# A change to a kernel

A Trainium2 kernel in raw Bass. Each change is traced through the code before it is run; then its result is given, and at the end why.

## The inputs

From the reference program:

~~~python
kernel_name = 'mk_xattn_ffn_d2_seqx_r8_94a3f3'
~~~

The reference program's inputs, by name, type and shape:

~~~text
x: float32 [8, 128, 256]
ctx_512: float32 [8, 128, 64]
L0_xattn_Wq: float32 [256, 256]
L0_xattn_Wkv_expand: float32 [512, 64]
L0_xattn_Wout: float32 [256, 256]
L0_ffn_w_gate_router: float32 [8, 256]
L0_ffn_w_gate_proj: float32 [8, 96, 256]
L0_ffn_w_up_proj: float32 [8, 96, 256]
L0_ffn_w_down_proj: float32 [8, 256, 96]
L1_ffn_w_up_q: int32 [1024, 256]
L1_ffn_w_up_scale: float32 [1024, 4]
L1_ffn_b_up: float32 [1024]
L1_ffn_w_up_lora_a: float32 [256, 16]
L1_ffn_w_up_lora_b: float32 [16, 1024]
L1_ffn_w_down_q: int32 [256, 1024]
L1_ffn_w_down_scale: float32 [256, 16]
L1_ffn_b_down: float32 [256]
L1_ffn_w_down_lora_a: float32 [1024, 16]
L1_ffn_w_down_lora_b: float32 [16, 256]
~~~

## The kernel

This version passes the check below. Parts that the changes do not touch are left out, as marked.

~~~python
from contextlib import ExitStack
import concourse.bass as bass
from concourse import mybir
F32 = mybir.dt.float32
BF16 = mybir.dt.bfloat16
I32 = mybir.dt.int32
U32 = mybir.dt.uint32
ALU = mybir.AluOpType
ACT = mybir.ActivationFunctionType
AX_X = mybir.AxisListType.X
P = 128
D = 256
DC = D // P
L = 64
NH0, HD0 = 16, 16
NH1, KV1, HD1 = 32, 8, 8
G1 = NH1 // KV1
E, F = 8, 96
FT = E * F // P
H = 1024
HT = H // P
R = 16
BLOCK = 64
W0 = NH0 * (HD0 + 1)
W1 = NH1 * (HD1 + 1)
EPS = 1e-5
MASKED = -1e30
TERMS = 6
Q_PARTS = {"h": (0, 3), "m": (3, 5), "l": (5, 6)}
LAG = {"P": 0,
       "A": 0,
       "M": 1,
       "K": 1,
       "B": 2,
       "F": 2,
       "G": 3}
DEPTH = max(LAG.values())
class Uses:
    def __init__(self, order, banks, rows):
        self.order, self.banks, self.rows = order, banks, rows
    def active(self, key, t):
        return 0 <= t - LAG[key[0]] < self.rows
    def bank(self, key):
        return self.order.index(key) % self.banks
    def before(self, key, t, bank=None):
        mine = [k for k in self.order if bank is None or self.bank(k) == bank]
        if not isinstance(t, int):
            return self.before(key, DEPTH, bank) + (t - DEPTH) * len(mine)
        n = sum(self.active(k, u) for u in range(t) for k in mine)
        return n + sum(self.active(k, t) for k in mine if self.order.index(k) < self.order.index(key))
    def at_start(self, t, bank):
        mine = [k for k in self.order if self.bank(k) == bank]
        if not isinstance(t, int):
            return self.at_start(DEPTH, bank) + (t - DEPTH) * len(mine)
        return sum(self.active(k, u) for u in range(t) for k in mine)
def build(nc, x, ctx, wq, wkv, wout, wr, wg, wu, wd, upq, ups, bup, upa, upb, dnq, dns, bdn, dna, dnb, out):
    ROWS = x.shape[0]
    N0, N1 = NH0 // 4, NH1 // 4
    NPT = 4
    work = Uses([("M", "xt"), ("B", "kt"), ("M", "rt"), ("P", "ct"), ("M", "gu", 0), ("P", "kv"), ("P", "xt"), ("M", "gu", 1),
                 ("P", "q"), ("P", "kt", 0), ("P", "kt", 1), ("M", "gu", 2), ("P", "qt", 0), ("P", "qt", 1), ("M", "wt"),
                 ("M", "wb", 0), ("M", "wb", 1), ("M", "dn"), ("F", "xt"), ("F", "up", 0), ("F", "up", 1)], 2, ROWS)
    near = Uses([("B", "qt", 0), ("B", "qt", 1)] + [("B", "nat", k) for k in range(N1)] + [("B", "mt")]
                + [("A", "nat", k) for k in range(N0)] + [("A", "mt"), ("A", "at"), ("A", "out")], 2, ROWS)
    far = Uses([("B", "s", k) for k in range(N1)] + [("A", "s", k) for k in range(N0)], 2, ROWS)
    with ExitStack() as stack:
        def sb(name, shape, dt=F32):
            return stack.enter_context(nc.sbuf_tensor(name, shape, dt))
        def psum(name, shape, dt=F32):
            return stack.enter_context(nc.psum_tensor(name, shape, dt))
        def sem(name):
            return stack.enter_context(nc.semaphore(name))
        def sems(name, n=2):
            return [sem(f"{name}{k}") for k in range(n)]
# ... lines 75 to 100 left out
        expert = sb("expert", [P, E])
        minus_one = sb("minus_one", [P, 1])
# ... lines 103 to 106 left out
        kexp0 = sb("kexp0", [P, NH0, P], BF16)
        qres0 = sb("qres0", [P, D])
        qexp0 = sb("qexp0", [P, NH0, P], BF16)
# ... lines 110 to 112 left out
        va0 = sb("va0", [P, NH0, HD0 + 1])
# ... lines 114 to 120 left out
        mexp = {s: sb(f"mexp{s}", [P, G1, P], BF16) for s in "AB"}
# ... lines 122 to 141 left out
        wexp = sb("wexp", [P, P], BF16)
# ... lines 143 to 150 left out
        qexp1 = sb("qexp1", [P, NH1, L], BF16)
        cinb = sb("cinb", [P, L])
        kres1 = sb("kres1", [P, L])
        kexp1 = sb("kexp1", [P, KV1, L], BF16)
        kz1 = sb("kz1", [P, KV1, P], BF16)
        va1 = sb("va1", [P, KV1, HD1 + 1])
        qt1 = sb("qt1", [P, NH1 // 2, P], BF16)
# ... lines 158 to 168 left out
        ld_kv, ld_q, ld_out, ld_moe, ld_down, ld_lora, ld_ffn = (sem(f"ld_{n}") for n in
                                                                 ("kv", "q", "out", "moe", "down", "lora", "ffn"))
        stored = sem("stored")
        pool_set, ident_ready, const_ready, zeroed_ready = sem("pool_set"), sem("ident_ready"), sem("const_ready"), sem("zeroed_ready")
        lora_mm, lora_copied = sem("lora_mm"), sem("lora_copied")
        deq_tmp, deq_ready = sem("deq_tmp"), sem("deq_ready")
        work.full, work.read, work.ps = sem("work_full"), sems("work_read"), ps_work
        near.full, near.read, near.ps = sem("near_full"), sems("near_read"), ps_near
        far.full, exp_ready, pv_done = sem("far_full"), sem("exp_ready"), sem("pv_done")
        ln_var, ln_pool, ln_rstd, xhat_ready = ({s: sem(f"{n}{s}") for s in norms} for n in
                                                ("ln_var", "ln_pool", "ln_rstd", "xhat_ready"))
        v0_ready, kh0_ready, km0_ready, kexp0_ready = sem("v0_ready"), sem("kh0_ready"), sem("km0_ready"), sem("kexp0_ready")
        v1_ready, kh1_ready, kres1_ready, km1_ready, kexp1_ready = (sem(n) for n in (
            "v1_ready", "kh1_ready", "kres1_ready", "km1_ready", "kexp1_ready"))
        qh0_ready, qm0_ready, qexp0_ready = sem("qh0_ready"), sem("qm0_ready"), sem("qexp0_ready")
        qh1_ready, qres1_ready, qm1_ready, qexp1_ready = sem("qh1_ready"), sem("qres1_ready"), sem("qm1_ready"), sem("qexp1_ready")
        mhigh_ready, mexp_ready, ao_ready = ({s: sem(f"{n}{s}") for s in "AB"} for n in ("mhigh_ready", "mexp_ready", "ao_ready"))
        x3_ready, xb_ready = sem("x3_ready"), sem("xb_ready")
        down_full, xo_ready = sem("down_full"), sem("xo_ready")
        gap_ready, egap_ready, idx_ready, wexp_ready = sem("gap_ready"), sem("egap_ready"), sem("idx_ready"), sem("wexp_ready")
        share_step = sem("share_step")
        th_ready, sg_ready, hid_ready = sem("th_ready"), sem("sg_ready"), sem("hid_ready")
        vstep = {s: sem(f"vstep{s}") for s in LAG}
        block = stack.enter_context(nc.Block())
        LD_FFN = 16 * 10
        VSTEPS = {"P": 1, "A": 2, "M": 3, "K": 0, "B": 2, "F": 0, "G": 0}
        LORA_BODY = [0, 0, 0, 0, 1, 1, 1, 1]
        N_CONST, N_ZEROED, N_LORA, SHARE_STEPS = 7, 11 + E, 8, 9
        def wait_at_least(eng, s, count):
            if not isinstance(count, int) or count > 0:
                eng.wait_ge(s, count)
        def detach(eng):
            eng.nop(nofuse=True)
        def bank(ring, key):
            return ring.ps[ring.bank(key)]
        def read_sem(ring, key):
            return ring.read[ring.bank(key)]
        def wait_free(eng, ring, key, t):
            wait_at_least(eng, read_sem(ring, key), ring.before(key, t, ring.bank(key)))
        def wait_full(eng, ring, key, t):
            eng.wait_ge(ring.full, ring.before(key, t) + 1)
        def wait_read(eng, ring, key, t):
            eng.wait_ge(read_sem(ring, key), ring.before(key, t, ring.bank(key)) + 1)
        def row_of(stage, t):
            return t - LAG[stage]
        def has_row(stage, t):
            return not isinstance(t, int) or 0 <= row_of(stage, t) < ROWS
        def pipeline(eng, body):
            for t in range(DEPTH):
                body(t)
            with eng.Fori(DEPTH, ROWS) as t:
                body(t)
            for t in range(ROWS, ROWS + DEPTH):
                body(t)
        def heads(ap, hd):
            return ap.rearrange("p (h d) -> p h d", d=hd)
        def slots(exp, hd):
            return exp[:, :, 0:TERMS * hd].rearrange("p h (s d) -> p h s d", d=hd)
        def repeated(ap, n, hd):
            return ap.rearrange("p (h s d) -> p h s d", s=1, d=hd).broadcast_to([P, ap.shape[1] // hd, n, hd])
        def dram_row(ap, r):
            return ap[bass.ds(r, 1), :, :].rearrange("a t c -> t (a c)")
        @block.sync
        def _(sp):
            def weights():
                sp.dma_start(wout_sb[:], wout.rearrange("(c p) n -> p c n", p=P)).then_inc(ld_out, 16)
                sp.dma_start(wr_sb[:], wr.rearrange("(c p) n -> p c n", p=P)).then_inc(ld_moe, 16)
                sp.dma_start(wg_sb[:], wg.rearrange("(c p) n -> p c n", p=P)).then_inc(ld_moe, 16)
                sp.dma_start(wu_sb[:], wu.rearrange("(c p) n -> p c n", p=P)).then_inc(ld_moe, 16)
                sp.dma_start(wd_sb[:], wd.rearrange("(c p) n -> p c n", p=P)).then_inc(ld_down, 16)
                for c in range(DC):
                    for half in range(2):
                        sp.dma_start(ups_sb[half * BLOCK:(half + 1) * BLOCK, c, :],
                                     ups[2 * c + half:2 * c + half + 1, :].broadcast_to([BLOCK, H])).then_inc(ld_ffn, 16)
                for half in range(2):
                    sp.dma_start(dns_sb[half * BLOCK:(half + 1) * BLOCK, :, :],
                                 dns.rearrange("(c a) n -> a c n", a=2)[half:half + 1, :, :].broadcast_to([BLOCK, HT, D])).then_inc(ld_ffn, 16)
                sp.dma_start(upq_sb[:], upq.rearrange("(c p) n -> p c n", p=P)).then_inc(ld_ffn, 16)
                sp.dma_start(dnq_sb[:], dnq.rearrange("(c p) n -> p c n", p=P)).then_inc(ld_ffn, 16)
                sp.dma_start(bup_sb[:], bup).then_inc(ld_ffn, 16)
                sp.dma_start(bdn_sb[:], bdn.broadcast_to([P, D])).then_inc(ld_ffn, 16)
            def body(t):
                if has_row("P", t):
                    r = row_of("P", t)
                    if not isinstance(t, int) or t > 0:
                        sp.wait_ge(v0_ready, r)
                        sp.wait_ge(xhat_ready["P"], r)
                    sp.dma_start(cin[:], dram_row(ctx, r)).then_inc(c_in, 16)
                    sp.dma_start(xin[:], dram_row(x, r)).then_inc(x_in, 16)
                if isinstance(t, int) and t == 0:
                    sp.dma_start(wkv_sb[:], wkv).then_inc(ld_kv, 16)
                    sp.dma_start(wq_sb[:], wq.rearrange("(c p) n -> p c n", p=P)).then_inc(ld_q, 16)
                if has_row("A", t):
                    r = row_of("A", t)
                    if not isinstance(t, int) or r > 0:
                        sp.wait_ge(ln_var["A"], r)
                    sp.dma_start(xres[:], dram_row(x, r)).then_inc(xres_in, 16)
                if isinstance(t, int) and t == 0:
                    weights()
                if has_row("K", t):
                    r = row_of("K", t)
                    if not isinstance(t, int) or r > 0:
                        sp.wait_ge(kexp1_ready, r)
                        sp.wait_ge(v1_ready, r)
                    sp.dma_start(cinb[:], dram_row(ctx, r)).then_inc(cinb_in, 16)
                if has_row("G", t):
                    r = row_of("G", t)
                    sp.wait_ge(xo_ready, r + 1)
                    sp.dma_start(dram_row(out, r), xo[:]).then_inc(stored, 16)
            pipeline(sp, body)
            sp.wait_ge(stored, 16 * ROWS)
        @block.gpsimd
        def _(pool):
            g = nc.gpsimd
            def zero(tensors):
                for t in tensors:
                    g.memset(t[:], 0.0).then_inc(pool_set, 1)
            def fill(t, value, pattern, base, cm, op=ALU.not_equal, ready=const_ready):
                g.affine_select(out=t, in_=t, compare_op=op, fill=value, base=base, pattern=pattern,
                                channel_multiplier=cm).then_inc(ready, 1)
# ... lines 289 to 328 left out
            def values(t):
# ... lines 330 to 334 left out
                detach(pool)
                g.tensor_copy(va1[:, :, 0:HD1], heads(cinb[:], HD1)).then_inc(v1_ready, 1)
            def hidden_weighed(t, k):
                if not has_row("M", t):
# ... lines 339 to 342 left out
            def router_weights(t):
# ... lines 344 to 347 left out
                def step(ins):
                    nonlocal done
                    done += 1
                    ins.then_inc(share_step, 1)
                    pool.wait_ge(share_step, SHARE_STEPS * r + done)
# ... lines 353 to 360 left out
                detach(pool)
                step(g.tensor_scalar(w2nd[:], expert[:], idxf[:, 1:2], p12[:, 1:2], ALU.is_equal, ALU.mult))
                step(g.tensor_tensor(wtok[:], w1st[:], w2nd[:], ALU.add))
                detach(pool)
                step(g.tensor_copy(wexp[:, 0:E], wtok[:]))
                step(g.tensor_tensor(wres[:], wtok[:], wexp[:, 0:E], ALU.subtract))
                detach(pool)
                step(g.tensor_copy(wexp[:, E:2 * E], wres[:]))
                g.tensor_tensor(wexp[:, 2 * E:3 * E], wres[:], wexp[:, E:2 * E], ALU.subtract).then_inc(wexp_ready, 1)
                assert done == SHARE_STEPS
            def body(t):
                layernorm_rstd("P", t)
                if isinstance(t, int) and t == 0:
                    constants()
                    pool.wait_ge(zeroed_ready, N_ZEROED)
                router_weights(t)
                key_parts(t)
                for k in range(FT // 2):
                    hidden_weighed(t, k)
                layernorm_rstd("B", t)
                if has_row("B", t):
                    if isinstance(t, int):
                        pool.wait_ge(ld_ffn, LD_FFN)
                    g.tensor_tensor(xb[:], x3[:], bdn_sb[:], ALU.add).then_inc(xb_ready, 1)
                values(t)
                layernorm_rstd("M", t)
                layernorm_rstd("A", t)
            pipeline(pool, body)
        @block.scalar
        def _(act):
            a = nc.scalar
            act.dma_start(upa_sb[:], upa).then_inc(ld_lora, 16)
            act.dma_start(upb_sb[:], upb).then_inc(ld_lora, 16)
            act.dma_start(dna_sb[:], dna).then_inc(ld_lora, 16)
            act.dma_start(dnb_sb[:], dnb).then_inc(ld_lora, 16)
            def copy_lora(t, b):
                if isinstance(t, int) and t == LORA_BODY[b]:
                    act.wait_ge(lora_mm, b + 1)
                    if b < N_LORA // 2:
                        a.activation(upw[:, b // 2, (b % 2) * 512:(b % 2 + 1) * 512], ps_lora[:], ACT.Copy).then_inc(lora_copied, 1)
                    else:
                        c = 2 * b - N_LORA
                        a.activation(dnw[:, c:c + 2, :], heads(ps_lora[:], D), ACT.Copy).then_inc(lora_copied, 1)
            def exps(s, t, k):
                if not has_row(s, t):
                    return
                key = (s, "s", k)
                n = far.before(key, t)
                act.wait_ge(far.full, n + 1)
                wait_at_least(act, pv_done, n - NPT + 1)
                a.activation(pt[far.order.index(key) % NPT][:], heads(ps_far[far.bank(key)][:], P), ACT.Exp,
                             scale=float(HD0 if s == "A" else HD1) ** -0.5).then_inc(exp_ready, 1)
            def copy_tiles(ring, key, dst, t):
                if has_row(key[0], t):
                    wait_full(act, ring, key, t)
                    a.activation(dst, heads(bank(ring, key)[:].bitcast(BF16), P), ACT.Copy).then_inc(read_sem(ring, key), 1)
            def transposed(ring, key, dst, t, n=DC):
                if has_row(key[0], t):
                    wait_full(act, ring, key, t)
                    a.activation(dst, heads(bank(ring, key)[:, 0:n * P], P), ACT.Copy).then_inc(read_sem(ring, key), 1)
            def keys_k(t):
                if has_row("K", t):
                    act.wait_ge(cinb_in, 16 * (row_of("K", t) + 1))
                    if has_row("B", t):
                        wait_full(act, work, ("B", "kt"), t)
                    a.activation(slots(kexp1, HD1)[:, :, 1:6:2, :], repeated(cinb[:], 3, HD1), ACT.Copy).then_inc(kh1_ready, 1)
            def keys_p(t):
                if has_row("P", t):
                    key = ("P", "kv")
                    wait_full(act, work, key, t)
                    kv = bank(work, key)
                    a.activation(slots(kexp0, HD0)[:, :, 1:6:2, :], repeated(kv[:, 0:D], 3, HD0), ACT.Copy).then_inc(kh0_ready, 1)
                    wait_at_least(act, ao_ready["A"], row_of("P", t))
                    a.activation(va0[:, :, 0:HD0], heads(kv[:, D:2 * D], HD0), ACT.Copy).then_inc(v0_ready, 1)
            def keys_p_middle(t):
                if has_row("P", t):
                    wait_read(act, work, ("P", "kv"), t)
                    a.activation(slots(kexp0, HD0)[:, :, 2:5:2, :], repeated(kres[:], 2, HD0), ACT.Copy).then_inc(km0_ready, 1)
            def queries_p(t):
                if has_row("P", t):
                    wait_full(act, work, ("P", "q"), t)
                    a.activation(slots(qexp0, HD0)[:, :, 0:3, :], repeated(bank(work, ("P", "q"))[:, 0:D], 3, HD0), ACT.Copy).then_inc(qh0_ready, 1)
            def queries_p_middle(t):
                if has_row("P", t):
                    wait_read(act, work, ("P", "q"), t)
                    a.activation(slots(qexp0, HD0)[:, :, 3:5, :], repeated(qres0[:], 2, HD0), ACT.Copy).then_inc(qm0_ready, 1)
            def queries_m(t):
                if has_row("M", t):
                    act.wait_ge(xhat_ready["M"], row_of("M", t) + 1)
                    a.activation(slots(qexp1, HD1)[:, :, 0:3, :], repeated(xhat["M"][:], 3, HD1), ACT.Copy).then_inc(qh1_ready, 1)
            def queries_m_middle(t):
                if has_row("M", t):
                    act.wait_ge(qres1_ready, row_of("M", t) + 1)
                    a.activation(slots(qexp1, HD1)[:, :, 3:5, :], repeated(qres1[:], 2, HD1), ACT.Copy).then_inc(qm1_ready, 1)
            def tanh(t, k):
                if has_row("M", t):
                    wait_full(act, work, ("M", "gu", k), t)
                    a.activation(th[:, 2 * k:2 * k + 2, :], heads(bank(work, ("M", "gu", k))[:, 0:2 * P], P), ACT.Tanh, scale=0.5).then_inc(th_ready, 1)
            def softmax_of_two(t):
                if has_row("M", t):
                    act.wait_ge(gap_ready, row_of("M", t) + 1)
                    a.activation(egap[:], gap[:], ACT.Exp).then_inc(egap_ready, 1)
            def relu(t, k):
                if has_row("F", t):
                    if isinstance(t, int):
                        act.wait_ge(ld_ffn, LD_FFN)
                    key = ("F", "up", k)
                    wait_full(act, work, key, t)
                    for n in range(4):
                        h = 4 * k + n
                        last = a.activation(hft[:, h, :], bank(work, key)[:, n * P:(n + 1) * P], ACT.Relu, bias=bup_sb[:, h:h + 1])
                    last.then_inc(read_sem(work, key), 1)
            def spread_weights(t, k):
                if has_row("M", t):
                    key = ("M", "wb", k)
                    n = 4 if k == 0 else FT - 4
                    wait_full(act, work, key, t)
                    a.activation(wb[:, 4 * k:4 * k + n, :], heads(bank(work, key)[:, 0:n * P], P), ACT.Copy).then_inc(read_sem(work, key), 1)
            def body(t):
                transposed(work, ("M", "xt"), xht1[:], t)
                copy_tiles(near, ("B", "qt", 1), qt1[:, 8:16, :], t)
                softmax_of_two(t)
                keys_k(t)
                tanh(t, 0)
                copy_lora(t, 0)
                keys_p(t)
                transposed(work, ("P", "xt"), xht0[:], t)
                keys_p_middle(t)
                copy_lora(t, 1)
                tanh(t, 1)
                queries_p(t)
                queries_p_middle(t)
                copy_lora(t, 2)
                copy_tiles(work, ("P", "kt", 1), kt0[:, 8:16, :], t)
                copy_lora(t, 3)
                tanh(t, 2)
                exps("B", t, 0)
                exps("B", t, 1)
                copy_tiles(work, ("P", "qt", 1), qt0[:, 8:16, :], t)
                copy_lora(t, 4)
                for k in range(2, 5):
                    exps("B", t, k)
                spread_weights(t, 0)
                exps("B", t, 5)
                spread_weights(t, 1)
                exps("B", t, 6)
                exps("B", t, 7)
                copy_lora(t, 5)
                exps("A", t, 0)
                exps("A", t, 1)
                exps("A", t, 2)
                transposed(work, ("F", "xt"), xht3[:], t)
                exps("A", t, 3)
                queries_m(t)
                relu(t, 0)
                queries_m_middle(t)
                copy_lora(t, 6)
                transposed(near, ("A", "at"), aot[:], t)
                relu(t, 1)
                copy_lora(t, 7)
            act.wait_ge(zeroed_ready, N_ZEROED)
            pipeline(act, body)
        @block.vector
        def _(dve):
            v = nc.vector
            now, steps = {}, {}
            def done(s, ins):
                steps[s] += 1
                ins.then_inc(vstep[s], 1)
                dve.wait_ge(vstep[s], VSTEPS[s] * row_of(s, now["t"]) + steps[s])
            def stats_of(s, src):
                done(s, v.bn_stats(stats[s][:], src[:]))
                detach(dve)
                v.bn_aggr(mv[s][:], stats[s][:]).then_inc(ln_var[s], 1)
            def normalise(s, t, src):
                dve.wait_ge(ln_rstd[s], row_of(s, t) + 1)
                v.tensor_scalar(xhat[s][:], src[:], mv[s][:, 0:1], rstd[s][:], ALU.subtract, ALU.mult).then_inc(xhat_ready[s], 1)
            def copy_transposes(ring, key, dst, t):
                if has_row(key[0], t):
                    wait_full(dve, ring, key, t)
                    v.tensor_copy(dst, heads(bank(ring, key)[:].bitcast(BF16), P)).then_inc(read_sem(ring, key), 1)
            def maximum(s, t, k):
                if not has_row(s, t):
                    return
                key = (s, "nat", k)
                wait_full(dve, near, key, t)
                src = bank(near, key)[:]
                if s == "B":
                    u, j = k // 2, 2 * (k % 2)
                    src = src.rearrange("p (j g k) -> p j g k", j=2, g=2)
                    dst = nmax[s][:, j:j + 2, 2 * u:2 * u + 2]
                else:
                    src = src.rearrange("p (j k) -> p j k", j=4)
                    dst = nmax[s][:, :, k]
                v.tensor_reduce(dst, src, AX_X, ALU.max, negate=True).then_inc(read_sem(near, key), 1)
            def maximum_parts(s, t):
                if not has_row(s, t):
                    return
                groups = KV1 if s == "B" else N0
                for k in range(2):
                    wait_read(dve, near, (s, "nat", (N1 if s == "B" else N0) - 1 - k), t)
                m = mexp[s]
                r = row_of(s, t)
# ... lines 564 to 567 left out
            def copy_maxima(s, t):
                if has_row(s, t):
                    key = (s, "mt")
                    wait_full(dve, near, key, t)
                    v.tensor_copy(mt[s][:], bank(near, key)[:, 0:2 * P].bitcast(BF16)).then_inc(read_sem(near, key), 1)
            def attended(s, t):
                nh, hd = (NH1, HD1) if s == "B" else (NH0, HD0)
# ... lines 575 to 579 left out
            def norm_p(t):
                if has_row("P", t):
                    dve.wait_ge(x_in, 16 * (row_of("P", t) + 1))
                    stats_of("P", xin)
            def router(t):
                if not has_row("M", t):
                    return
                key = ("M", "rt")
                wait_full(dve, work, key, t)
                v.tensor_copy(score[:], bank(work, key)[:, 0:E]).then_inc(read_sem(work, key), 1)
            def top_two(t):
                if not has_row("M", t):
                    return
                wait_read(dve, work, ("M", "rt"), t)
                detach(dve)
                done("M", v.max(top8[:], score[:]))
                v.tensor_tensor(gap[:], top8[:, 1:2], top8[:, 0:1], ALU.subtract).then_inc(gap_ready, 1)
                detach(dve)
                done("M", v.max_index(idx8[:], top8[:], score[:]))
                v.tensor_copy(idxf[:], idx8[:, 0:2]).then_inc(idx_ready, 1)
            def hidden(t, k):
                if not has_row("M", t):
                    return
                key = ("M", "gu", k)
                n = (FT // 2) * row_of("M", t) + k + 1
                two = slice(2 * k, 2 * k + 2)
                dve.wait_ge(th_ready, n)
                v.scalar_tensor_tensor(sg[:, two, :], th[:, two, :], 1.0, heads(bank(work, key)[:, 0:2 * P], P), ALU.add, ALU.mult).then_inc(sg_ready, 1)
                dve.wait_ge(sg_ready, n)
                v.tensor_tensor(su[:, two, :], sg[:, two, :], heads(bank(work, key)[:, 2 * P:4 * P], P), ALU.mult).then_inc(read_sem(work, key), 1)
            def keys_p(t):
                if has_row("P", t):
                    key = ("P", "kv")
                    dve.wait_ge(kh0_ready, row_of("P", t) + 1)
                    dve.wait_ge(v0_ready, row_of("P", t) + 1)
                    v.tensor_tensor(heads(kres[:], HD0), heads(bank(work, key)[:, 0:D], HD0),
                                    slots(kexp0, HD0)[:, :, 1, :], ALU.subtract).then_inc(read_sem(work, key), 1)
            def low_part(s, t, exp, hd, res, slot, middle, ready):
                if has_row(s, t):
                    dve.wait_ge(middle, row_of(s, t) + 1)
                    x = slots(exp, hd)
                    v.tensor_tensor(x[:, :, slot, :], heads(res[:], hd), x[:, :, 4, :], ALU.subtract).then_inc(ready, 1)
            def queries_p(t):
                if has_row("P", t):
                    key = ("P", "q")
                    dve.wait_ge(qh0_ready, row_of("P", t) + 1)
                    v.tensor_tensor(heads(qres0[:], HD0), heads(bank(work, key)[:, 0:D], HD0), slots(qexp0, HD0)[:, :, 0, :],
                                    ALU.subtract).then_inc(read_sem(work, key), 1)
            def keys_b(t):
                if has_row("B", t):
                    key = ("B", "kt")
                    wait_full(dve, work, key, t)
                    tiles = heads(bank(work, key)[:, 0:2 * P].bitcast(BF16), P)
                    for half in range(2):
                        rows = slice(half * L, (half + 1) * L)
                        last = v.tensor_copy(kz1[rows, half::2, :], tiles[rows])
                    last.then_inc(read_sem(work, key), 1)
            def end_a(t):
                if has_row("A", t):
                    key = ("A", "out")
                    wait_full(dve, near, key, t)
                    dve.wait_ge(xres_in, 16 * (row_of("A", t) + 1))
                    v.tensor_tensor(x1[:], xres[:], bank(near, key)[:, 0:D], ALU.add).then_inc(read_sem(near, key), 1)
                    wait_read(dve, near, key, t)
                    stats_of("A", x1)
            def end_m(t):
                if not has_row("M", t):
                    return
                key = ("M", "dn")
# ... lines 649 to 652 left out
            def norm_m(t):
                if not has_row("M", t):
                    return
                r = row_of("M", t)
# ... lines 657 to 660 left out
                    last = v.tensor_scalar(dst[:, :, :, g, :], src[:, :, g, :, :], mv["M"][:, 0:1], rstd["M"][:], ALU.subtract, ALU.mult)
                last.then_inc(xhat_ready["M"], 1)
                dve.wait_ge(xhat_ready["M"], r + 1)
                dve.wait_ge(qh1_ready, r + 1)
                v.tensor_tensor(heads(qres1[:], HD1), heads(xhat["M"][:], HD1), slots(qexp1, HD1)[:, :, 0, :],
                                ALU.subtract).then_inc(qres1_ready, 1)
            def dequantise(t, at, w, q, s, step):
                if not isinstance(t, int) or t != at:
                    return
                if step == 0:
                    dve.wait_ge(ld_ffn, LD_FFN)
                    v.scalar_tensor_tensor(s[:], q[:], -7.5, s[:], ALU.add, ALU.mult).then_inc(deq_tmp, 1)
                else:
                    dve.wait_ge(deq_tmp, 2)
                    dve.wait_ge(lora_copied, N_LORA // 2 if w is upw else N_LORA)
                    v.tensor_tensor(w[:], w[:], s[:], ALU.add).then_inc(deq_ready, 1)
            for t in [kexp0, qexp0, mexp["A"], mexp["B"], kexp1, kz1, qexp1, wexp]:
                v.memset(t[:], 0.0).then_inc(zeroed_ready, 1)
            v.memset(minus_one[:], -1.0).then_inc(zeroed_ready, 1)
            for t in [va0, va1]:
                v.memset(t[:], 1.0).then_inc(zeroed_ready, 1)
            for e in range(E):
                v.memset(expert[:, e:e + 1], float(e)).then_inc(zeroed_ready, 1)
            dve.wait_ge(zeroed_ready, N_ZEROED)
            def body(t):
                now["t"] = t
                steps.update({s: 0 for s in LAG})
                norm_p(t)
                keys_b(t)
                copy_transposes(near, ("B", "qt", 0), qt1[:, 0:8, :], t)
                router(t)
                if has_row("P", t):
                    key = ("P", "ct")
                    wait_full(dve, work, key, t)
                    v.tensor_copy(ct[:], bank(work, key)[0:L, 0:P]).then_inc(read_sem(work, key), 1)
                top_two(t)
                if has_row("P", t):
                    normalise("P", t, xin)
                maximum("B", t, 0)
                hidden(t, 0)
                maximum("B", t, 1)
                keys_p(t)
                maximum("B", t, 2)
                maximum("B", t, 3)
                low_part("P", t, kexp0, HD0, kres, 0, km0_ready, kexp0_ready)
                dequantise(t, 1, dnw, dnq_sb, dns_sb, 0)
                maximum("B", t, 4)
                hidden(t, 1)
                maximum("B", t, 5)
                queries_p(t)
                copy_transposes(work, ("P", "kt", 0), kt0[:, 0:8, :], t)
                maximum("B", t, 6)
                low_part("P", t, qexp0, HD0, qres0, 5, qm0_ready, qexp0_ready)
                dequantise(t, 1, upw, upq_sb, ups_sb, 1)
                maximum("B", t, 7)
                maximum_parts("B", t)
                copy_maxima("B", t)
                if has_row("G", t):
                    r = row_of("G", t)
                    dve.wait_ge(down_full, r + 1)
                    dve.wait_ge(xb_ready, r + 1)
                    wait_at_least(dve, stored, 16 * r)
                    v.tensor_tensor(xo[:], xb[:], ps_pv["B"][:, 0:D], ALU.add).then_inc(xo_ready, 1)
                hidden(t, 2)
                copy_transposes(work, ("P", "qt", 0), qt0[:, 0:8, :], t)
                maximum("A", t, 0)
                if has_row("M", t):
# ... lines 728 to 740 left out
                    v.tensor_tensor(x3[:], x2[:], ao["B"][:], ALU.add).then_inc(x3_ready, 1)
                    dve.wait_ge(x3_ready, r + 1)
                    stats_of("B", x3)
                    normalise("B", t, x3)
                end_m(t)
                norm_m(t)
                low_part("M", t, qexp1, HD1, qres1, 5, qm1_ready, qexp1_ready)
                if has_row("A", t):
                    attended("A", t)
                end_a(t)
                if has_row("A", t):
                    normalise("A", t, x1)
                assert all(steps[s] == VSTEPS[s] for s in LAG if has_row(s, t)), steps
            pipeline(dve, body)
        @block.tensor
        def _(pe):
            m = nc.tensor
            def lora(t, b):
                if not isinstance(t, int) or t != LORA_BODY[b]:
                    return
                if b == 0:
                    pe.wait_ge(ld_lora, 64)
                else:
                    pe.wait_ge(lora_copied, b)
                if b < N_LORA // 2:
                    m.matmul(ps_lora[:], upa_sb[:, (b // 2) * P:(b // 2 + 1) * P], upb_sb[:, (b % 2) * 512:(b % 2 + 1) * 512],
                             start=True, stop=True).then_inc(lora_mm, 1)
                else:
                    for n in range(2):
                        c = 2 * b - N_LORA + n
                        last = m.matmul(ps_lora[:, n * D:(n + 1) * D], dna_sb[:, c * P:(c + 1) * P], dnb_sb[:], start=True, stop=True)
                    last.then_inc(lora_mm, 1)
            def transpose_rows(ring, key, src, t, chunks):
                wait_free(pe, ring, key, t)
                for n, c in enumerate(chunks):
                    last = m.transpose(bank(ring, key)[:, n * P:(n + 1) * P], src[:, c * P:(c + 1) * P], idf[:])
                last.then_inc(ring.full, 1)
            def transpose_tiles(ring, key, tiles, t):
                wait_free(pe, ring, key, t)
                to = bank(ring, key)[:].bitcast(BF16)
                for k, tile in enumerate(tiles):
                    last = m.transpose(to[:, k * P:(k + 1) * P], tile, idb[:])
                last.then_inc(ring.full, 1)
            def product(ring, key, t, left, right, chunks, width=D):
                wait_free(pe, ring, key, t)
                for c in range(chunks):
                    last = m.matmul(bank(ring, key)[:, 0:width], left[:, c, :], right[:, c, :], start=c == 0, stop=c == chunks - 1)
                last.then_inc(ring.full, 1)
            def natural(s, t, k):
                if not has_row(s, t):
                    return
                key = (s, "nat", k)
                wait_free(pe, near, key, t)
                to = bank(near, key)
                if s == "B":
                    if k == 0:
                        wait_read(pe, work, ("B", "kt"), t)
                    if k % 4 == 0:
                        wait_read(pe, near, ("B", "qt", k // 4), t)
                    u = k // 2
                    for jj in range(2):
                        j = 2 * (k % 2) + jj
                        last = m.matmul(to[:, jj * 2 * P:(jj + 1) * 2 * P], qt1[:, 4 * u + j, :], kz1[:, 2 * u:2 * u + 2, :],
                                        start=True, stop=True)
                else:
                    if k == 0:
                        for n in range(2):
                            wait_read(pe, work, ("P", "kt", n), t)
                            wait_read(pe, work, ("P", "qt", n), t)
                    m.matmul(to[:], idb[:], maskq[:], start=True, stop=False, skip_group_check=True)
                    for j in range(4):
                        h = 4 * k + j
                        last = m.matmul(to[:, j * P:(j + 1) * P], qt0[:, h, :], kt0[:, h, :], start=False, stop=True,
                                        skip_group_check=True)
                last.then_inc(near.full, 1)
            def transpose_maxima(s, t):
                if has_row(s, t):
                    pe.wait_ge(mexp_ready[s], row_of(s, t) + 1)
                    transpose_tiles(near, (s, "mt"), [mexp[s][:, j, :] for j in range(G1)], t)
            def shifted(s, t, k):
# ... lines 821 to 824 left out
                if k == 0:
                    wait_read(pe, near, (s, "mt"), t)
                to = ps_far[far.bank(key)]
                if s == "B":
# ... lines 829 to 838 left out
            def weigh_values(s, t, k):
                if not has_row(s, t):
                    return
                key = (s, "s", k)
                r = row_of(s, t)
                pe.wait_ge(exp_ready, far.before(key, t) + 1)
                if k == 0:
                    if s == "B":
                        wait_at_least(pe, xo_ready, r)
                    else:
                        wait_at_least(pe, ao_ready[s], r)
                    pe.wait_ge(v1_ready if s == "B" else v0_ready, r + 1)
                w = (HD1 if s == "B" else HD0) + 1
                for j in range(4):
                    h = 4 * k + j
                    value = va1[:, k, :] if s == "B" else va0[:, h, :]
                    last = m.matmul(ps_pv[s][:, h * w:(h + 1) * w], pt[far.order.index(key) % NPT][:, j, :], value, start=True, stop=True)
                last.then_inc(pv_done, 1)
            def gate_up(t, k):
                if not has_row("M", t):
                    return
                key = ("M", "gu", k)
                if isinstance(t, int):
                    pe.wait_ge(ld_moe, 48)
                wait_free(pe, work, key, t)
                for n, w in enumerate((wg_sb, wu_sb)):
                    for tile in range(2):
                        f = 2 * k + tile
                        for c in range(DC):
                            last = m.matmul(bank(work, key)[:, (2 * n + tile) * P:(2 * n + tile + 1) * P], w[:, c, f * P:(f + 1) * P], xht1[:, c, :],
                                            start=c == 0, stop=c == DC - 1)
                last.then_inc(work.full, 1)
            def down(t, chunks):
                if not has_row("G", t):
                    return
                r = row_of("G", t)
                if 0 in chunks:
                    if isinstance(t, int):
                        pe.wait_ge(deq_ready, 2)
                    pe.wait_ge(ao_ready["B"], r + 1)
                    for n in range(2):
                        pe.wait_ge(work.read[n], work.at_start(t, n))
                for c in chunks:
                    last = m.matmul(ps_pv["B"][:, 0:D], hft[:, c, :], dnw[:, c, :], start=c == 0, stop=c == HT - 1, skip_group_check=True)
                if HT - 1 in chunks:
                    last.then_inc(down_full, 1)
            def up(t, k, tiles=range(4)):
                if not has_row("F", t):
                    return
                key = ("F", "up", k)
                if 0 in tiles:
                    wait_read(pe, work, ("F", "xt"), t)
                    if isinstance(t, int):
                        pe.wait_ge(deq_ready, 1)
                    wait_free(pe, work, key, t)
                for n in tiles:
                    h = 4 * k + n
                    for c in range(DC):
# ... lines 897 to 900 left out
            def weights_spread(t, k):
                if not has_row("M", t):
                    return
                key = ("M", "wb", k)
                wait_read(pe, work, ("M", "wt"), t)
                wait_free(pe, work, key, t)
                sel = sele[:].rearrange("p e f -> p (e f)")
                for n in range(4 if k == 0 else FT - 4):
                    f = 4 * k + n
                    last = m.matmul(bank(work, key)[:, n * P:(n + 1) * P], sel[:, f * P:(f + 1) * P], wt[:], start=True, stop=True)
                last.then_inc(work.full, 1)
            def transpose_queries_p(t, c):
                if has_row("P", t):
                    pe.wait_ge(qexp0_ready, row_of("P", t) + 1)
                    transpose_tiles(work, ("P", "qt", c), [qexp0[:, 8 * c + k, :] for k in range(8)], t)
            def transpose_keys_p(t, c):
                if has_row("P", t):
                    pe.wait_ge(kexp0_ready, row_of("P", t) + 1)
                    transpose_tiles(work, ("P", "kt", c), [kexp0[:, 8 * c + k, :] for k in range(8)], t)
            def body(t):
                mm, b, a_, p_, f = (has_row(s, t) for s in ("M", "B", "A", "P", "F"))
                down(t, range(4))
                if b:
                    pe.wait_ge(qexp1_ready, row_of("B", t) + 1)
                    for c in range(2):
                        transpose_tiles(near, ("B", "qt", c), [qexp1[:, 2 * k:2 * k + 2, :].rearrange("p h s -> p (h s)") for k in range(8 * c, 8 * c + 8)], t)
                if mm:
                    pe.wait_ge(xhat_ready["A"], row_of("M", t) + 1)
                    transpose_rows(work, ("M", "xt"), xhat["A"], t, range(DC))
                if b:
                    pe.wait_ge(kexp1_ready, row_of("B", t) + 1)
                    transpose_tiles(work, ("B", "kt"), [kexp1[:, 2 * u:2 * u + 2, :].rearrange("p g s -> p (g s)") for u in range(KV1 // 2)], t)
                down(t, [4])
                if mm:
                    if isinstance(t, int):
                        pe.wait_ge(ld_moe, 48)
                    wait_read(pe, work, ("M", "xt"), t)
                    product(work, ("M", "rt"), t, xht1, wr_sb, DC, E)
                if p_:
                    key = ("P", "ct")
                    pe.wait_ge(c_in, 16 * (row_of("P", t) + 1))
                    wait_free(pe, work, key, t)
                    detach(pe)
                    m.transpose(bank(work, key)[0:L, 0:P], cin[:], idf[:]).then_inc(work.full, 1)
                lora(t, 0)
                gate_up(t, 0)
                natural("B", t, 0)
                natural("B", t, 1)
                if p_:
                    key = ("P", "kv")
                    if isinstance(t, int):
                        pe.wait_ge(ld_kv, 16)
                    wait_read(pe, work, ("P", "ct"), t)
                    wait_free(pe, work, key, t)
                    m.matmul(bank(work, key)[:], ct[:], wkv_sb[:], start=True, stop=True).then_inc(work.full, 1)
                down(t, [5])
                natural("B", t, 2)
                if p_:
                    pe.wait_ge(xhat_ready["P"], row_of("P", t) + 1)
                    transpose_rows(work, ("P", "xt"), xhat["P"], t, range(DC))
                lora(t, 1)
                natural("B", t, 3)
                down(t, [6])
                gate_up(t, 1)
                natural("B", t, 4)
                if p_:
                    if isinstance(t, int):
                        pe.wait_ge(ld_q, 16)
                    wait_read(pe, work, ("P", "xt"), t)
                    product(work, ("P", "q"), t, xht0, wq_sb, DC)
                lora(t, 2)
                natural("B", t, 5)
                natural("B", t, 6)
                down(t, [7])
                transpose_keys_p(t, 0)
                transpose_keys_p(t, 1)
                lora(t, 3)
                natural("B", t, 7)
# ... lines 979 to 984 left out
                lora(t, 4)
                if isinstance(t, int) and t == 0:
                    pe.wait_ge(const_ready, N_CONST)
                for k in range(N0):
                    weigh_values("B", t, k)
                    shifted("B", t, k + 2)
                    natural("A", t, k)
                    if mm and k == 0:
                        pe.wait_ge(wexp_ready, row_of("M", t) + 1)
                        transpose_tiles(work, ("M", "wt"), [wexp[:]], t)
                    if k >= 2:
                        weights_spread(t, k - 2)
                lora(t, 5)
                weigh_values("B", t, 4)
                shifted("B", t, 6)
                weigh_values("B", t, 5)
                shifted("B", t, 7)
                transpose_maxima("A", t)
                weigh_values("B", t, 6)
                shifted("A", t, 0)
                weigh_values("B", t, 7)
                shifted("A", t, 1)
                weigh_values("A", t, 0)
                shifted("A", t, 2)
                if mm:
                    if isinstance(t, int):
                        pe.wait_ge(ld_down, 16)
                    pe.wait_ge(hid_ready, (FT // 2) * (row_of("M", t) + 1))
                    product(work, ("M", "dn"), t, hid, wd_sb, FT)
                if f:
                    pe.wait_ge(xhat_ready["B"], row_of("F", t) + 1)
                    transpose_rows(work, ("F", "xt"), xhat["B"], t, range(DC))
                weigh_values("A", t, 1)
                shifted("A", t, 3)
                up(t, 0)
                weigh_values("A", t, 2)
                weigh_values("A", t, 3)
                up(t, 1, range(3))
                lora(t, 6)
                if a_:
                    pe.wait_ge(ao_ready["A"], row_of("A", t) + 1)
                    transpose_rows(near, ("A", "at"), ao["A"], t, range(DC))
                up(t, 1, [3])
                if a_:
                    if isinstance(t, int):
                        pe.wait_ge(ld_out, 16)
                    wait_read(pe, near, ("A", "at"), t)
                    product(near, ("A", "out"), t, aot, wout_sb, DC)
                lora(t, 7)
            pe.wait_ge(ident_ready, 2)
            pipeline(pe, body)
    return nc
_INS = ["x", "ctx", "wq", "wkv", "wout", "wr", "wg", "wu", "wd", "upq", "ups", "bup", "upa", "upb", "dnq", "dns", "bdn", "dna", "dnb"]
def kernel(x, ctx_512, L0_xattn_Wq, L0_xattn_Wkv_expand, L0_xattn_Wout, L0_ffn_w_gate_router, L0_ffn_w_gate_proj,
# ... lines 1039 to 1058 left out
    for name in _INS:
        a = np.ascontiguousarray(laid[name])
        arrays[f"in_{name}_dram"] = a
        args.append(nc.dram_tensor(f"in_{name}_dram", a.shape, mybir.dt.from_np(a.dtype), kind="ExternalInput").ap())
    out = nc.dram_tensor("out_dram", laid["x"].shape, F32, kind="ExternalOutput").ap()
# ... lines 1064 to 1067 left out
~~~

## The check

Each version is built for the chip and then run in the instruction-level simulator with its race detector on. The run must end, and the outputs must be finite and agree with the reference within bounds. A version can fail by a data race, a semaphore race, a deadlock, NaN or inf, wrong values, a read of memory that it has not written, or a refusal by the build. The simulator fills memory that was never written with NaN and refuses most reads of bytes that still belong to an earlier tile. The race detector takes semaphore waits and drains, with what follows from them, as order. Queue order serves between TensorE's matmuls and transposes, except in the row-tile case below; on another engine it does not order a compute instruction's write after an earlier compute instruction's read, whatever the distance. It also counts as data races, when nothing orders them, two engines on one PSUM bank and 32-partition quadrant, reads included; two matmuls from different row tiles of one tiling mode into one bank and quadrant; and two Pool instructions in which different Q7 cores both read or both write the same 16 partitions, the cores being counted from each operand's start partition. A wait on an engine's compute instruction covers its earlier compute instructions. Most reads of SBUF or PSUM bytes last written under another tensor's name are refused, padding included.

## Change 1, to the kernel above

~~~diff
--- before.py
+++ after.py
@@ -26,7 +26,6 @@
 EPS = 1e-5
 MASKED = -1e30
 TERMS = 6
-Q_PARTS = {"h": (0, 3), "m": (3, 5), "l": (5, 6)}
 LAG = {"P": 0,
        "A": 0,
        "M": 1,
@@ -192,7 +191,7 @@
         block = stack.enter_context(nc.Block())
         LD_FFN = 16 * 10
         VSTEPS = {"P": 1, "A": 2, "M": 3, "K": 0, "B": 2, "F": 0, "G": 0}
-        LORA_BODY = [0, 0, 0, 0, 1, 1, 1, 1]
+        LORA_BODY = 1
         N_CONST, N_ZEROED, N_LORA, SHARE_STEPS = 7, 11 + E, 8, 9
         def wait_at_least(eng, s, count):
             if not isinstance(count, int) or count > 0:
@@ -394,7 +393,7 @@
             act.dma_start(dna_sb[:], dna).then_inc(ld_lora, 16)
             act.dma_start(dnb_sb[:], dnb).then_inc(ld_lora, 16)
             def copy_lora(t, b):
-                if isinstance(t, int) and t == LORA_BODY[b]:
+                if isinstance(t, int) and t == LORA_BODY:
                     act.wait_ge(lora_mm, b + 1)
                     if b < N_LORA // 2:
                         a.activation(upw[:, b // 2, (b % 2) * 512:(b % 2 + 1) * 512], ps_lora[:], ACT.Copy).then_inc(lora_copied, 1)
@@ -438,6 +437,8 @@
                     a.activation(slots(kexp0, HD0)[:, :, 2:5:2, :], repeated(kres[:], 2, HD0), ACT.Copy).then_inc(km0_ready, 1)
             def queries_p(t):
                 if has_row("P", t):
+                    if isinstance(t, int) and t == 0:
+                        act.wait_ge(zeroed_ready, N_ZEROED)
                     wait_full(act, work, ("P", "q"), t)
                     a.activation(slots(qexp0, HD0)[:, :, 0:3, :], repeated(bank(work, ("P", "q"))[:, 0:D], 3, HD0), ACT.Copy).then_inc(qh0_ready, 1)
             def queries_p_middle(t):
@@ -518,7 +519,7 @@
                 transposed(near, ("A", "at"), aot[:], t)
                 relu(t, 1)
                 copy_lora(t, 7)
-            act.wait_ge(zeroed_ready, N_ZEROED)
+            act.wait_ge(zeroed_ready, 2)
             pipeline(act, body)
         @block.vector
         def _(dve):
@@ -674,28 +675,31 @@
                     dve.wait_ge(deq_tmp, 2)
                     dve.wait_ge(lora_copied, N_LORA // 2 if w is upw else N_LORA)
                     v.tensor_tensor(w[:], w[:], s[:], ALU.add).then_inc(deq_ready, 1)
-            for t in [kexp0, qexp0, mexp["A"], mexp["B"], kexp1, kz1, qexp1, wexp]:
-                v.memset(t[:], 0.0).then_inc(zeroed_ready, 1)
-            v.memset(minus_one[:], -1.0).then_inc(zeroed_ready, 1)
-            for t in [va0, va1]:
-                v.memset(t[:], 1.0).then_inc(zeroed_ready, 1)
-            for e in range(E):
-                v.memset(expert[:, e:e + 1], float(e)).then_inc(zeroed_ready, 1)
-            dve.wait_ge(zeroed_ready, N_ZEROED)
+            def set_up():
+                for t in [qexp0, mexp["A"], mexp["B"], kexp1, kz1, qexp1, wexp]:
+                    v.memset(t[:], 0.0).then_inc(zeroed_ready, 1)
+                v.memset(minus_one[:], -1.0).then_inc(zeroed_ready, 1)
+                v.memset(va1[:], 1.0).then_inc(zeroed_ready, 1)
+                for e in range(E):
+                    v.memset(expert[:, e:e + 1], float(e)).then_inc(zeroed_ready, 1)
+            v.memset(kexp0[:], 0.0).then_inc(zeroed_ready, 1)
+            v.memset(va0[:], 1.0).then_inc(zeroed_ready, 1)
             def body(t):
                 now["t"] = t
                 steps.update({s: 0 for s in LAG})
                 norm_p(t)
                 keys_b(t)
-                copy_transposes(near, ("B", "qt", 0), qt1[:, 0:8, :], t)
                 router(t)
                 if has_row("P", t):
                     key = ("P", "ct")
                     wait_full(dve, work, key, t)
                     v.tensor_copy(ct[:], bank(work, key)[0:L, 0:P]).then_inc(read_sem(work, key), 1)
+                copy_transposes(near, ("B", "qt", 0), qt1[:, 0:8, :], t)
                 top_two(t)
                 if has_row("P", t):
                     normalise("P", t, xin)
+                if isinstance(t, int) and t == 0:
+                    set_up()
                 maximum("B", t, 0)
                 hidden(t, 0)
                 maximum("B", t, 1)
@@ -706,8 +710,8 @@
                 dequantise(t, 1, dnw, dnq_sb, dns_sb, 0)
                 maximum("B", t, 4)
                 hidden(t, 1)
+                queries_p(t)
                 maximum("B", t, 5)
-                queries_p(t)
                 copy_transposes(work, ("P", "kt", 0), kt0[:, 0:8, :], t)
                 maximum("B", t, 6)
                 low_part("P", t, qexp0, HD0, qres0, 5, qm0_ready, qexp0_ready)
@@ -756,7 +760,7 @@
         def _(pe):
             m = nc.tensor
             def lora(t, b):
-                if not isinstance(t, int) or t != LORA_BODY[b]:
+                if not isinstance(t, int) or t != LORA_BODY:
                     return
                 if b == 0:
                     pe.wait_ge(ld_lora, 64)
@@ -876,9 +880,10 @@
                     if isinstance(t, int):
                         pe.wait_ge(deq_ready, 2)
                     pe.wait_ge(ao_ready["B"], r + 1)
-                    for n in range(2):
+                for c in chunks:
+                    if c % 4 == 0:
+                        n = work.bank(("F", "up", c // 4))
                         pe.wait_ge(work.read[n], work.at_start(t, n))
-                for c in chunks:
                     last = m.matmul(ps_pv["B"][:, 0:D], hft[:, c, :], dnw[:, c, :], start=c == 0, stop=c == HT - 1, skip_group_check=True)
                 if HT - 1 in chunks:
                     last.then_inc(down_full, 1)
@@ -918,8 +923,9 @@
                     pe.wait_ge(kexp0_ready, row_of("P", t) + 1)
                     transpose_tiles(work, ("P", "kt", c), [kexp0[:, 8 * c + k, :] for k in range(8)], t)
             def body(t):
-                mm, b, a_, p_, f = (has_row(s, t) for s in ("M", "B", "A", "P", "F"))
-                down(t, range(4))
+                mm, b, a_, p_ = (has_row(s, t) for s in ("M", "B", "A", "P"))
+                if a_:
+                    down(t, range(4))
                 if b:
                     pe.wait_ge(qexp1_ready, row_of("B", t) + 1)
                     for c in range(2):
@@ -930,7 +936,8 @@
                 if b:
                     pe.wait_ge(kexp1_ready, row_of("B", t) + 1)
                     transpose_tiles(work, ("B", "kt"), [kexp1[:, 2 * u:2 * u + 2, :].rearrange("p g s -> p (g s)") for u in range(KV1 // 2)], t)
-                down(t, [4])
+                if a_:
+                    down(t, [4])
                 if mm:
                     if isinstance(t, int):
                         pe.wait_ge(ld_moe, 48)
@@ -946,6 +953,8 @@
                 gate_up(t, 0)
                 natural("B", t, 0)
                 natural("B", t, 1)
+                if not a_:
+                    down(t, range(5))
                 if p_:
                     key = ("P", "kv")
                     if isinstance(t, int):
@@ -959,8 +968,8 @@
                     pe.wait_ge(xhat_ready["P"], row_of("P", t) + 1)
                     transpose_rows(work, ("P", "xt"), xhat["P"], t, range(DC))
                 lora(t, 1)
+                down(t, [6])
                 natural("B", t, 3)
-                down(t, [6])
                 gate_up(t, 1)
                 natural("B", t, 4)
                 if p_:
@@ -1011,7 +1020,7 @@
                         pe.wait_ge(ld_down, 16)
                     pe.wait_ge(hid_ready, (FT // 2) * (row_of("M", t) + 1))
                     product(work, ("M", "dn"), t, hid, wd_sb, FT)
-                if f:
+                if has_row("F", t):
                     pe.wait_ge(xhat_ready["B"], row_of("F", t) + 1)
                     transpose_rows(work, ("F", "xt"), xhat["B"], t, range(DC))
                 weigh_values("A", t, 1)
~~~

### Trace

1. Hunks in the diff's order.
   - `Q_PARTS` is deleted. `LORA_BODY` becomes the scalar 1, so all eight lora products run at t=1 (`ps_lora`, `lora_mm`, `lora_copied`).
   - `copy_lora` and `lora` compare against that scalar.
   - ACT `queries_p` waits `zeroed_ready` ≥ 19 at t=0, and the ACT pre-loop wait falls to 2.
   - The DVE memsets are split: `kexp0` and `va0` first, 17 others in `set_up()` after `normalise("P", 0)`. DVE's own wait is gone.
   - `copy_transposes` of `("B","qt",0)` moves behind `router` and the `ct` copy. DVE `queries_p` moves ahead of `maximum("B",5)`.
   - `down` waits per half on one work read semaphore. Its chunks move on PE, and `[6]` goes before `natural("B", t, 3)`.
   - `f` is replaced by `has_row("F", t)`.

2. Names. No printed line uses `Q_PARTS`. `LORA_BODY` has only the two changed uses. `f` in PE `body` had one printed use, now replaced. Left-out lines cannot be checked. Closed for what is printed.

3. `zeroed_ready` count. Early: `kexp0`, `va0` = 2. `set_up`: 7 zeros, `minus_one`, `va1`, 8 `expert` columns = 17. The total of 19 matches `N_ZEROED = 11 + E`. Only DVE increments it, and the first two increments are exactly `kexp0` and `va0`, so ACT's wait for 2 names those two.

4. Does the late `set_up` deadlock at t=0? DVE runs `norm_p`, the `ct` copy, `normalise("P")`, then `set_up`. `normalise` needs `ln_rstd["P"]` ≥ 1, from Pool's `layernorm_rstd("P", t)`, which precedes `pool.wait_ge(zeroed_ready, N_ZEROED)`. The `ct` copy needs PE's `ident_ready` wait and `c_in`. ACT's wait for 19 comes after `keys_p`, `transposed` and `keys_p_middle`. `keys_p_middle` needs DVE `keys_p`, which is issued after `set_up` and waits only for ACT's earlier `kh0_ready` and `v0_ready`. No cycle in printed lines. `constants` and `layernorm_rstd` are left out.

5. Who reads or overwrites the zeroed tensors, now that DVE's own wait is gone?
   - `kexp0`: ACT writes slots 1, 3, 5 after zeroed 2. DVE reads slot 1 after `kh0_ready` and writes slot 0 after `km0_ready`. Both chain back to ACT's wait.
   - `va0`: ACT writes it after 2, and PE reads the ones column after `v0_ready`.
   - `qexp0`: ACT writes it after 19. DVE `queries_p` waits `qh0_ready`, so DVE is then also behind all 19 memsets.
   - `mexp["A"]` first: `maximum_parts("A", 0)` is reached after the nat tiles, which need P `qt`, hence `qexp0_ready`. `mexp["B"]`, `kz1` (`keys_b` at t=2), `kexp1` (ACT at t=1) and `qexp1` (t=1) come later still.
   - `wexp`, `expert`, `va1`: Pool touches them after its wait for 19. PE reads `wexp` after `wexp_ready`.
   - `minus_one`: no printed reader. Were it read in the left-out `layernorm_rstd("P", 0)`, it would precede the write; the printed lines do not show that.
   The Trainium skill's Vector page says that the DRAIN after each op does not make a same-engine read-after-write safe; here each printed pair passes through an ACT, Pool or PE semaphore, so none rests on it.

6. Lora at t=1: does the chain run? PE's `lora(1,0)` waits `ld_lora` 64; b≥1 waits `lora_copied` ≥ b.
   - b=0: PE issues it after `ct`. ACT copies after `tanh(t,0)`, which needs `gu 0`, issued right after `lora(0)`.
   - b=1: PE after P `xt`; ACT after `keys_p_middle`, which needs DVE `keys_p`.
   - b=2: PE after the `q` product; ACT after `queries_p_middle`, which needs DVE `queries_p`.
   - b=3: PE after both `kt` transposes; ACT after its `kt 1` copy.
   - b=4..7 keep their body and places, with counts 4..7 required.
   Each PE write to `ps_lora` follows the previous copy by wait. Its allocation is left out. If it shares a bank with `ps_pv["B"]`, that tensor's first printed use is `weigh_values("B", 2, 0)`, behind `exp_ready` from an ACT exp issued after copy 7, so it is ordered.

7. DVE `dequantise(t, 1, upw, ..., 1)` now needs `lora_copied` ≥ 4 within the same body. Can PE reach `lora(3)` without DVE going further? `kt 0` is work index 9, bank 1, needing `gu 1` read by `hidden(t,1)`, already issued. `kt 1` is index 10, bank 0, needing `q` read by `queries_p`, already issued. `kexp0_ready` comes from the earlier `low_part`. ACT's copy 3 sits before `tanh(t,2)`. So the wait is met. `deq_ready` is asked for by `up` at t=2, later.

8. DVE reorders. `copy_transposes` after `ct`: PE issues `qt 0`, `qt 1`, M `xt`, B `kt`, `rt`, `ct`, `gu 0` before `natural("B",0)`, the first line asking for `qt 0` to be read. Router and `ct` therefore need nothing from the moved copy. `queries_p` before `maximum("B",5)`: PE's `q` product precedes `natural 5` and follows `natural 4`, whose slot needs `maximum 2`, already issued. The `score` read still waits for `("M","rt")` read. No cycle, no lost wait.

9. `down` waits. Work indices: `up 0` is 19, bank 1; `up 1` is 20, bank 0. Chunk 0 waits `read[1]` ≥ `at_start(t,1)` and chunk 4 waits `read[0]` ≥ `at_start(t,0)`. `up 0` is the last bank 1 use of a body and `up 1` the last of bank 0, so each count is reached only by the matching relu of t−1. Reads in one bank are serialised by `wait_free`, so another increment cannot stand in. Chunks 1–3 and 5–7 follow on PE. The `relu` increment rides on the fourth activation, and a wait covers the earlier three.

10. `down` order by trip. t=3 and middle: `has_row("A")` true, order 0–3, 4, 5, 6, 7. t=8, 9, 10: the first two calls are skipped, `range(5)` runs after `natural 1`, then 5, 6, 7. Every chunk runs once, chunk 0 starts, chunk 7 increments `down_full`. At t=8 by chunk 4, `read[0]` may already exceed the count; ≥ holds.
    `ps_pv["B"]`: chunk 0 still waits `ao_ready["B"]`; the next `weigh_values("B")` waits `xo_ready`. `hft` is rewritten by relu only after `up` is full, which PE issues after chunk 7. The Trainium skill's TensorE page says matmuls complete in program order, so those reads are done.
    In the Fori, `deq_ready` 2 is not waited at t=3. PE has by then waited `xhat_ready["B"]` at t=2 and waits `ao_ready["B"]`; the place of the `dnw` second step is left out and its lora timing is unaltered.

11. Weighing. The riskiest new access is the DVE write into `qexp0` after its late memset, closed by ACT's `act.wait_ge(zeroed_ready, N_ZEROED)` ahead of `qh0_ready`; next is the halved `down` wait, closed by the bank of `("F","up",c // 4)`. What remains is an unseen reader of `minus_one` or an unseen use of a deleted name. The forecast is a pass.

Verdict before the run: it passes the check (chance of passing: 87 in 100).

### Result

The version passed the check.

## Why change 1 passed

A near version failed with a data race:

~~~text
RaceCondition: Single-core race (core 0)
WRITE(va0) without proper synchronization with prior op WRITE(va0) which is DVE instruction #14, but this WRITE is only synchronized with DVE instructions through #4.
Prior Instruction I-990 : DVE Memset out=[dt.float32@va0_set:[[272, 128], [1, 272]]] mode=Const constant=1065353216  update:S[zeroed_ready]++1
Current Instruction I-508 : ACT Activation out=[dt.float32@va0_set:[[272, 128], [17, 16], [1, 16]]] in=[dt.float32@ps_work1_set+256:[[512, 128], [1, 256]], 0, 1, 0] func=ActivationFunctionType.Copy  update:S[v0_ready]++1
~~~

From that version to this one (the hunks that bear on the fault; 6 others are left out):

~~~diff
--- before.py
+++ after.py
@@ -521,5 +520,5 @@
                 relu(t, 1)
                 copy_lora(t, 7)
-            act.wait_ge(zeroed_ready, 1)
+            act.wait_ge(zeroed_ready, 2)
             pipeline(act, body)
         @block.vector
@@ -681,9 +680,9 @@
                     v.memset(t[:], 0.0).then_inc(zeroed_ready, 1)
                 v.memset(minus_one[:], -1.0).then_inc(zeroed_ready, 1)
-                for t in [va0, va1]:
-                    v.memset(t[:], 1.0).then_inc(zeroed_ready, 1)
+                v.memset(va1[:], 1.0).then_inc(zeroed_ready, 1)
                 for e in range(E):
                     v.memset(expert[:, e:e + 1], float(e)).then_inc(zeroed_ready, 1)
             v.memset(kexp0[:], 0.0).then_inc(zeroed_ready, 1)
+            v.memset(va0[:], 1.0).then_inc(zeroed_ready, 1)
             def body(t):
                 now["t"] = t
~~~

The change lowers ACT's wait before the loop from all 19 increments of `zeroed_ready` to `act.wait_ge(zeroed_ready, 2)` and moves most memsets into `set_up()`. The easiest place to break is a tensor that ACT fills in `keys_p` at t=0, before the wait for `N_ZEROED` in `queries_p`. There are two: `kexp0` and `va0`. Both are now memset first, ahead of `body`, so the value 2 means exactly these two writes have finished.

The near version shows the alternative. It memset only `kexp0` early, left `va0` in `set_up()` under `for t in [va0, va1]:`, and had ACT wait for 1. The message names the pair: the DVE Memset of `va0` (I-990, DVE instruction #14) and the ACT Activation that writes 16 of every 17 columns of `va0` and increments `v0_ready` (I-508). ACT was synchronised with DVE only through #4, so nothing ordered the two writes. A late memset could overwrite V with ones.

The rule comes from the message and the check: a write on one engine after a write on another needs a wait that covers the first. `qexp0`, the next memset tensor that ACT fills, is covered by `act.wait_ge(zeroed_ready, N_ZEROED)` ahead of `qh0_ready`.

On a chip. No chip run of this version is shown, and a pass in the simulator leaves that open.

The trace in hindsight. The forecast was right. Steps 3 and 5 decided it: the first two increments are `kexp0` and `va0`, and ACT's write of `va0` follows the wait for 2. Recounted: 2 + 7 + 1 + 1 + 8 = 19.

Step 11 ranked `qexp0` as riskiest; the near run failed on `va0`, which step 5 had closed.

Step 10 is right that at t=8 "by chunk 4, `read[0]` may already exceed the count": M `xt` and `rt`, both in bank 0, are active and have been read by then, since `gu 0` waits for that bank to be free and PE issues it before `range(5)`. The wait asks only for earlier bodies, so `≥` holds.

Doubts about `minus_one` and deleted names, resting on left-out lines, are settled by the pass.

To carry over. When a wait for all set-up writes is cut to a smaller count, list every set-up tensor the waiting engine touches before its next full wait, and check that the first increments of that semaphore are exactly those tensors' writes.
